# A change to a kernel

A Trainium2 kernel in raw Bass. Each change is traced through the code before it is run; then its result is given, and at the end why.

## The inputs

The reference program's inputs, by name, type and shape:

~~~text
x: float32 [4, 1024, 512]
cond_1024: float32 [4, 512]
L0_cond_ln_g: float32 [512]
L0_cond_ln_b: float32 [512]
L0_cond_Wg: float32 [512, 512]
L0_cond_bg: float32 [512]
L0_cond_Wb: float32 [512, 512]
L0_cond_bb: float32 [512]
L0_cond_Wqkv: float32 [1536, 512]
L0_cond_bqkv: float32 [1536]
L0_cond_Wp: float32 [512, 512]
L0_cond_bp: float32 [512]
L0_cond_W1: float32 [2048, 512]
L0_cond_b1: float32 [2048]
L0_cond_W2: float32 [512, 2048]
L0_cond_b2: float32 [512]
~~~

## The kernel

This version passes the check below. Parts that the changes do not touch are left out, as marked.

~~~python
from contextlib import ExitStack
import concourse.bass as bass
from concourse import mybir
ALU = mybir.AluOpType
ACT = mybir.ActivationFunctionType
AX = mybir.AxisListType
F32 = mybir.dt.float32
FR = mybir.dt.float32r
F16 = mybir.dt.float16
BF16 = mybir.dt.bfloat16
EPS = 1e-05
SPLIT = [(0, 0), (0, 1), (1, 0)]
PROJECTED = {(0, "start"): [(0, 0, 0, 6)], (1, "start"): [(1, 0, 0, 6)],
             (2, "mid"): [(2, 0, 0, 6)], (2, "end"): [(2, 1, 0, 6)]}
for _fill in range(3, 10):
    PROJECTED[4 * _fill - 8, "end"] = [(_fill, 0, 0, 6)]
    PROJECTED[4 * _fill - 6, "mid"] = [(_fill, 1, 0, 3)]
# ... lines 18 to 25 left out
PAIR_ADD_STEP = {0: 2, 2: 3, 4: 0, 6: 1}
# ... lines 27 to 40 left out
def conditioned_attention(nc, x, cond, ln_g, ln_b, Wg, bg, Wb, bb, Wqkv, bqkv, Wp, bp, out):
    B, N, D = x.shape
    HD = 32
    H = D // HD
    DC = D // 128
    NV = B * H
    NT = B * N // 128
    ITERS = NV // 4
    PAIRS = NT // 2
    LEAD = N // 256 + 1
    QW = N // 4
    ROOT = float(D) ** 0.5
    SLOTS = 8
    LAST_TILES = PAIRS - LEAD
    FIRST_OUTS = H // 4
    END = ITERS - FIRST_OUTS
# ... lines 57 to 71 left out
    with ExitStack() as ctx:
        def sb(name, shape, dt=F32):
            return ctx.enter_context(nc.sbuf_tensor(name, shape, dt))
        def sem(name):
            return ctx.enter_context(nc.semaphore(name))
# ... lines 77 to 79 left out
        ps_s = ctx.enter_context(nc.psum_tensor("ps_s", [128, 512], F32))
# ... lines 81 to 100 left out
        o_stage = sb("o_stage", [128, 2, 512])
# ... lines 102 to 127 left out
        fin_rcp = p32[:, 1, 0:QW]
# ... lines 129 to 157 left out
        pair_added = sem("pair_added")
        sum_done = sem("sum_done")
        o_taken = sem("o_taken")
        s_taken = sem("s_taken")
# ... lines 162 to 179 left out
        out_hi = sem("out_hi")
        out_lo = sem("out_lo")
        out_projected = sem("out_projected")
        out_summed = sem("out_summed")
        out_stat = sem("out_stat")
        out_pool = sem("out_pool")
        y_out = [sem(f"y_out{s}") for s in range(2)]
        acc_in = [sem(f"acc_in{e}") for e in range(2)]
        acc_ready = sem("acc_ready")
        pre_in = [sem(f"pre_in{a}") for a in range(2)]
        pre_normed = sem("pre_normed")
        pre_high = sem("pre_high")
        pre_low = sem("pre_low")
# ... lines 193 to 198 stand in the diff
        fin_lo = sem("fin_lo")
        fin_projected = sem("fin_projected")
        fin_stat = sem("fin_stat")
        fin_pow = sem("fin_pow")
        fin_scaled = sem("fin_scaled")
        fin_y = sem("fin_y")
        fin_act = sem("fin_act")
        fin_pool = sem("fin_pool")
        fin_ready = sem("fin_ready")
        fin_out = sem("fin_out")
        LAST = ITERS - 1
        LATE = END - 1
        PRE_LOAD_STEP = {11 + 2 * t: t for t in range(8)}
# ... lines 212 to 219 left out
        LATE_SUM_STEP = {9: 0, 11: 1}
# ... lines 221 to 230 left out
        def need(eng, semaphore, value):
            if not isinstance(value, int) or value > 0:
                eng.wait_ge(semaphore, value)
# ... lines 234 to 260 left out
        def ring_uses(i, s, k, last):
            uses = []
            for pos, ahead, item in ring_items(k):
# ... lines 264 to 266 left out
                uses.append((i + (s + ahead) // 4, (s + ahead) % 4, item,
                             A_LEAD + 17 * (4 * i + s) + pos - gone, (A_LEAD + 17 * s + pos) % 2))
            return uses
# ... lines 270 to 273 left out
        W_BANK = [ps_st[:, 0, :], ps_st[:, 1, :], ps_st[:, 2, :], ps_s[:]]
        LEAD_BANK = W_BANK + [ps_st[:, 0, :], ps_st[:, 1, :], ps_w[:], ps_o[:]]
        LEAD_BEFORE = [4 - 8, 5 - 8, 2 - 8, 3 - 8, 0, 1, 6 - 8, 7 - 8]
# ... lines 277 to 282 left out
        FIN_BANK = [ps_st[:, 0, :], ps_st[:, 1, :], ps_st[:, 2, :], ps_a[:, 0, :], ps_a[:, 1, :], ps_w[:], ps_s[:], ps_o[:]]
        RING_ALL = max(use[3] for s in range(4) for k in range(8) for use in ring_uses(LAST, s, k, True)) + 1
        block = ctx.enter_context(nc.Block())
        @block.sync
        def _(sp):
# ... lines 288 to 315 left out
            def at_tile(tiles, T):
                per = N // 128
                part = tiles[bass.ds(T // per, 1), bass.ds(T % per, 1)]
# ... lines 319 to 352 left out
            def store_att(v, s):
                slot = s % 2
                sp.wait_ge(o_taken, v + 1)
                for e in range(4):
                    sp.dma_start(att_heads[bass.ds(v, 1), e].rearrange("v d n -> (v d) n"),
                                 o_stage[HD * e:HD * e + HD, slot, 0:QW]).then_inc(att_out[slot], 16)
            def store_sums(v, s):
                slot = s % 2
                sp.wait_ge(s_taken, v + 1)
                for e in range(4):
                    sp.dma_start(sum_t[HD * e:HD * e + HD, s, :], o_stage[HD * e:HD * e + 1, slot, QW:2 * QW]
# ... lines 364 to 387 left out
            def load_pre(t):
# ... lines 389 to 391 left out
                    sp.wait_ge(out_normed, 2 * LATE + a + 1 + OUT_BEFORE)
                else:
                    sp.wait_ge(pre_low, t - 1)
                if t == 0:
                    sp.wait_ge(rcp_out, 16 * LAST + ONE)
                sp.dma_start(att_t[:, a, 0:DC - 1], at_tile(att_tiles, 2 * END + t)[:, 0:DC - 1]).then_inc(pre_in[a], 16)
                per = N // 128
                T = 2 * END + t
                part = rcp_tiles[T // per:T // per + 1, T % per:T % per + 1, :, 0:DC - 1]
                for s in range(4):
                    sp.dma_start(scale_t[32 * s:32 * s + 32, a, 0:DC - 1],
                                 part[:, :, s].rearrange("b t c n -> (b t) c n").to_broadcast([32, DC - 1, 128])
# ... lines 404 to 410 stand in the diff
            sp.wait_ge(ln_pool, 8)
            load_gain(gq_s, gq_in, 1)
            for a in range(2):
                load_x(1, a)
            with sp.Fori(0, LEAD - 2) as p:
                for fill in range(2, 6):
                    store_rows(p, fill, lead=True)
                sp.wait_ge(ln_pool, 8 * p + 16)
                load_gain(gq_s, gq_in, p + 2)
                for a in range(2):
                    load_x(p + 2, a)
                for a in range(2):
# ... lines 423 to 445 left out
            def iteration(i, tiles, norms, outs, first=False, last=False, gather=False):
                pair = i - FIRST_OUTS
                for s in range(4):
                    u = 4 * i + s
                    for k in range(8):
                        step = 8 * s + k
                        if step == 0:
# ... lines 453 to 457 left out
                            wait_pairs(i + LEAD if tiles else PAIRS)
                        if k == 1 and not (last and s > 0):
                            need(sp, st_ready, 16 * u)
                            load_stacks(u + 3, (s + 3) % 4)
                        if k == 4 and not (first and s == 0) and not (last and s > 0):
                            store_att(u - 1, (s + 3) % 4)
                        if k == 4 and not (last and s > 0):
                            need(sp, pv_done, 4 * u)
# ... lines 466 to 470 left out
                        elif k == 7 and not (first and s == 0):
                            store_sums(u - 1, (s + 3) % 4)
                        if outs and step == RESIDUAL_LOAD_STEP:
                            for a in range(2):
                                load_residual(pair, a)
                        if step == RECIP_STORE_STEP and not first:
# ... lines 477 to 484 left out
                        if gather and step in ACC_LOAD_STEP:
# ... lines 486 to 488 left out
                        if outs and step == OUT_LOAD_STEP and not last:
# ... lines 490 to 495 left out
                        if tiles:
# ... lines 497 to 501 left out
            iteration(0, True, True, False, first=True)
            with sp.Fori(1, FIRST_OUTS) as i:
                iteration(i, True, True, False)
            with sp.Fori(FIRST_OUTS, LAST_TILES - 1) as i:
                iteration(i, True, True, True)
            iteration(LAST_TILES - 1, True, False, True)
            iteration(LAST_TILES, False, False, True, gather=True)
            with sp.Fori(LAST_TILES + 1, ITERS - 1) as i:
                iteration(i, False, False, True)
            iteration(ITERS - 1, False, False, True, last=True)
            for half in range(2):
                sp.wait_ge(fin_normed, half + 1)
                for e in range(2):
                    sp.dma_start(fin_t[3 * HD:4 * HD, e * QW + half * 128:e * QW + half * 128 + 128],
                                 o_stage[HD * e:HD * e + HD, 1, half * 128:half * 128 + 128]).then_inc(fin_in[half], 16)
# ... lines 517 to 524 left out
        def _(pe):
# ... lines 526 to 554 left out
            def stage(pair, fill, part, lead=False, lo=0, hi=6):
                bank = bank_of(fill, lead)
                if part == 0 and lo == 0:
                    before = LEAD_BEFORE[fill] if lead else fill - 1
                    pe.wait_ge(tile_ev, 8 * pair + before + 1 + PAIR_BEFORE)
# ... lines 560 to 587 left out
            def a_item(g, s, item, m, parity):
                v = 4 * g + s
                need(pe, a_used, m - 1)
                if item == 16:
                    pe.wait_ge(max_chain, 3 * v + 1)
                    pe.transpose(ps_a[0:8, parity, 0:128], neg_max[:, s % 2, :], f_ident).then_inc(a_ready, 1)
                    return
                t, half = item // 2, item % 2
                if item == 0:
                    pe.wait_ge(qk_in[s], 96 * g + 96)
                pe.matmul(ps_a[:, parity, :], q_stack[0:96, s, t * 128:(t + 1) * 128],
                          k_stack[0:96, s, half * 512:(half + 1) * 512], start=True, stop=True).then_inc(a_ready, 1)
            def turned_scores(g, s, k, e):
# ... lines 601 to 605 left out
                need(pe, exp_done, 64 * g + 16 * s + ST_AFTER[2 * k + e] + 1)
                pe.matmul(ps_st[:, ST_BANK[2 * k + e], :], k_stack[0:98, s, k * 128:(k + 1) * 128],
                          q_stack[0:98, s, e * 512:(e + 1) * 512], start=True, stop=True).then_inc(st_ready, 1)
            def weighted(g, s, k):
                v = 4 * g + s
                if k == 0:
# ... lines 612 to 614 left out
                    need(pe, o_taken, v)
                if k % 2 == 0:
                    pe.wait_ge(exp_done, 64 * g + 16 * s + 2 * k + 4)
                for e in range(4):
                    mm = pe.matmul(ps_o[HD * e:HD * e + HD, 0:QW], v_head[:, s, k, :], p32[:, k, e * QW:(e + 1) * QW],
# ... lines 620 to 622 left out
            def pair_sums(g, s, j):
                v = 4 * g + s
                if j == 0:
                    need(pe, s_taken, v)
                pe.wait_ge(pair_added, 16 * g + 4 * s + j + 1)
                for e in range(4):
                    mm = pe.matmul(ps_s[HD * e:HD * e + HD, 0:QW], root_s[:], p32[:, 2 * j + 1, e * QW:(e + 1) * QW],
                                   start=(j == 0), stop=(j == 3))
                mm.then_inc(sum_done, 1)
            def slab_sums(g, s, j):
                v = 4 * g + s
                if j == 0:
                    pe.wait_ge(s_taken, v)
                for k in (2 * j, 2 * j + 1):
                    for e in range(4):
                        mm = pe.matmul(ps_s[HD * e:HD * e + HD, 0:QW], root_s[:], p32[:, k, e * QW:(e + 1) * QW],
                                       start=(k == 0), stop=(k == 7))
                mm.then_inc(sum_done, 1)
            def fin_part(n):
                t = FIN_ORDER[n]
                pe.wait_ge(fin_lo, t % 2 + 1)
                rows = slice(t * 128, (t + 1) * 128)
                for m, (left, rp) in enumerate(((fin_high, 0), (fin_high, 1), (fin_low, 0))):
                    mm = pe.matmul(FIN_BANK[n], left[:, rows], wp_s[:, rp, DC - 1, :], start=False, stop=(m == 2))
# ... lines 647 to 658 left out
            for a in range(2):
                stage(0, a, 0, lead=True)
            with pe.Fori(0, LEAD - 1) as p:
                for fill in range(2, 8):
                    for part in range(2):
                        stage(p, fill, part, lead=True)
                for a in range(2):
                    stage(p + 1, a, 0, lead=True)
            for step in range(LEAD_STEPS):
                for m in range(*LEAD_SPAN.get(step, (0, 0))):
                    v, item = lead_item(m)
                    a_item(0, v, item, m, m % 2)
                if step in LEAD_STAGE:
# ... lines 672 to 678 stand in the diff
                        step = 8 * s + k
                        uses = ring_uses(i, s, k, last)
                        def project(at):
                            if last:
                                if at == "end" and step in LATE_MM_STEP:
                                    for part in range(2):
                                        out_part(pair, LATE_MM_STEP[step], part)
                                if at == "end" and step in PRE_MM_STEP:
                                    pre_part(PRE_MM_STEP[step])
                                return
                            for fill, part, lo, hi in PROJECTED.get((step, at), ()):
                                if fill < 8 and tiles:
                                    if fill == 0 and outs:
                                        pe.wait_ge(out_summed, 2 * pair + ONE)
                                    stage(i + LEAD, fill, part, lo=lo, hi=hi)
                                elif fill >= 8 and outs:
                                    if (fill, part, lo) == (8, 0, 0):
# ... lines 696 to 734 stand in the diff
                                a_item(*use)
                        project("last")
            iteration(0, True, False, first=True)
            with pe.Fori(1, FIRST_OUTS) as i:
                iteration(i, True, False)
# ... lines 740 to 752 stand in the diff
                    pe.wait_ge(exp_done, 16 * NV)
                if n == 3:
                    pe.wait_ge(a_used, RING_ALL)
                if n == 6:
                    pe.wait_ge(fin_normed, 2)
                    for m in range(2):
                        fin_part(m)
                pe.matmul(FIN_BANK[n], f_ident, acc[t], start=True, stop=False)
            for m in range(2, 8):
                fin_part(m)
        @block.scalar
        def _(act):
            for c in range(len(chunks)):
# ... lines 766 to 772 left out
                nc.scalar.activation(dst, bank, ACT.Copy).then_inc(w_high, 1)
                if c == NG - 1:
                    act.wait_ge(cond_turned, 1)
                    nc.scalar.activation(condT[:].rearrange("p c n -> p (c n)"), ps_w[:, 0:4 * DC], ACT.Copy
                                         ).then_inc(cond_ready, 1)
            act.wait_ge(s_bias, 64)
            def tile_high(pair, fill, lead=False):
                bank = bank_of(fill, lead)
                act.wait_ge(tile_mm, 8 * pair + fill + 1)
                if fill < 2:
                    nc.scalar.activation(hT_s[:, 0, :, fill * 128:(fill + 1) * 128],
                                         bank.rearrange("p (c n) -> p c n", c=DC), ACT.Copy).then_inc(tile_hi, 1)
                    return
                w, half = (fill - 2) // 2, fill % 2
                act.wait_ge(qk_out[half], 64 * pair + (0 if lead else 32 * w) + ONE)
                for c in range(2):
                    high = nc.scalar.activation(qk_slot(fill, 0, lead)[:, c * 256:(c + 1) * 256], bank[:, c * 256:(c + 1) * 256],
                                                ACT.Identity, bias=bqk_s[:, 2 * half + c, w:w + 1])
                high.then_inc(tile_hi, 1)
            def out_high(pair, a):
                act.wait_ge(out_normed, 2 * pair + a + 1 + OUT_BEFORE)
                act.wait_ge(out_projected, 2 * (pair - 1) + a + 1 + OUT_BEFORE)
                nc.scalar.activation(oT_s[:, a, 0], att_t[:, a], ACT.Copy).then_inc(out_hi, 1)
            def take_out(v, s, end=False):
                act.wait_ge(pv_done, 4 * v + 4)
                if not (isinstance(v, int) and v < 2):
                    act.wait_ge(att_out[s % 2], ATT_LAST if end else 128 * (v // 2))
# ... lines 800 to 806 stand in the diff
                    act.wait_ge(out_projected, 2 * LATE + t + 1 + OUT_BEFORE)
# ... lines 808 to 820 stand in the diff
                tile_high(0, a, lead=True)
            with act.Fori(0, LEAD - 1) as p:
                for fill in range(2, 6):
                    tile_high(p, fill, lead=True)
                for a in range(2):
# ... lines 826 to 832 stand in the diff
                    fill = TAKEN_AT.get(step) if tiles else None
                    if first and step == 2:
                        for half in range(2):
# ... lines 836 to 845 stand in the diff
                    highs = LATE_HIGH_STEP if last else OUT_HIGH_STEP
                    if outs and step in highs:
                        out_high(pair, highs[step])
                    if last and step in PRE_HIGH_STEP:
                        pre_split(PRE_HIGH_STEP[step])
            iteration(0, True, False, first=True)
            with act.Fori(1, FIRST_OUTS) as i:
                iteration(i, True, False)
# ... lines 854 to 860 stand in the diff
                act.wait_ge(fin_normed, half + 1)
                for e in range(2, 4):
                    nc.scalar.dma_start(fin_t[3 * HD:4 * HD, e * QW + half * 128:e * QW + half * 128 + 128],
                                        o_stage[HD * e:HD * e + HD, 1, half * 128:half * 128 + 128]).then_inc(fin_in[half], 16)
            for half in range(2):
                for slot in range(2):
                    act.wait_ge(att_out[slot], ATT_LAST + 64 * (1 - slot))
                act.wait_ge(fin_in[half], 64)
                parts = [rows.rearrange("p (e h n) -> p e h n", h=2, n=128)[:, :, half] for rows in (fin_high, fin_t)]
                nc.scalar.activation(parts[0], parts[1], ACT.Copy).then_inc(fin_hi, 1)
            for n, t in enumerate(FIN_ORDER):
                if n in ACT_TILES:
                    act.wait_ge(fin_scaled, ACT_TILES.index(n) + 1)
                    nc.scalar.activation(acc[t], FIN_BANK[n], ACT.Identity, scale=fin_std[:, n, 1:2], bias=fin_nb[:, n:n + 1])
                    nc.scalar.activation(fin_copy[ACT_TILES.index(n)], FIN_BANK[n], ACT.Copy).then_inc(fin_act, 1)
        @block.vector
        def _(dve):
            V = nc.vector
            V.memset(root_s[:], ROOT)
            V.memset(k_stack[96:98, :, :].bitcast(F32), 1.0).then_inc(ones_set, 1)
            dve.wait_ge(s_bias, 64)
            for half in range(2):
                V.tensor_copy(bv_s[:, half * 256:(half + 1) * 256],
                              bias_stage[half].rearrange("p (d w) -> p d w", w=3)[:, :, 2]).then_inc(bv_ready, 1)
            def stats(rows, bn, mv, done):
                V.bn_stats(bn, rows)
                dve.drain()
                V.bn_aggr(mv, bn).then_inc(done, 1)
            def tile_stats(pair, a):
                dve.wait_ge(x_in[a], 16 * pair + 16)
                need(dve, ln_pool, 8 * (pair - 1) + 4 * a + 4)
# ... lines 892 to 896 left out
            V.tensor_tensor(small4[0], ps_a[0:4, 0, :], small4[3], ALU.add).then_inc(gain_chain, 1)
            V.tensor_tensor(small4[4], ps_a[0:4, 1, :], small4[4], ALU.add).then_inc(gain_chain, 1)
            dve.wait_ge(gain_chain, 2)
            V.tensor_tensor(small4[3], small4[0], small4[1], ALU.mult).then_inc(gain_chain, 1)
            V.tensor_tensor(small4[2], small4[0], small4[2], ALU.mult).then_inc(gain_chain, 1)
            dve.wait_ge(gain_chain, 4)
            V.tensor_tensor(small4[4], small4[4], small4[2], ALU.add).then_inc(gain_chain, 1)
            for c in range(NG, len(chunks)):
# ... lines 905 to 908 left out
                rows = slice(part * 128, (part + 1) * 128)
                V.tensor_tensor(both[:, 1, :, rows], bank, both[:, 0, :, rows].bitcast(F32), ALU.subtract
                                ).then_inc(w_low, 1)
            dve.wait_ge(bv_ready, 2)
            def take(pair, fill, lead=False):
                bank = bank_of(fill, lead)
                if fill < 2:
                    dve.wait_ge(tile_hi, 6 * pair + fill + 1)
                    high, low = (hT_s[:, e, :, fill * 128:(fill + 1) * 128] for e in range(2))
                    V.tensor_tensor(low, bank.rearrange("p (c n) -> p c n", c=DC), high.bitcast(F32), ALU.subtract
                                    ).then_inc(tile_ev, 1)
                elif fill < 6:
                    w, half = (fill - 2) // 2, fill % 2
                    dve.wait_ge(tile_hi, 6 * pair + fill + 1)
                    for c in range(2):
                        cols = slice(c * 256, (c + 1) * 256)
                        rest = V.scalar_tensor_tensor(out=qk_slot(fill, 1, lead)[:, cols], in0=bank[:, cols],
# ... lines 926 to 929 left out
                else:
# ... lines 931 to 933 left out
                    V.tensor_tensor(v_parts[:, a, :, :], bank.rearrange("p (h d) -> p h d", h=H),
                                    bv_s[:].rearrange("p (h d) -> p h d", h=H), ALU.add).then_inc(tile_ev, 1)
            def recips(i):
# ... lines 937 to 939 left out
                V.reciprocal(rcp_t[:], sum_t[:]).then_inc(rcp_done, 1)
            def out_sum(pair, a):
                P = 2 * pair + a
                dve.wait_ge(out_projected, P + 1 + OUT_BEFORE)
                dve.wait_ge(res_ready, P + 1)
                dve.wait_ge(out_pool, 10 * pair + ONE)
                V.tensor_tensor(h1_t[:, a, :], ps_w[:], res_t[:, a, :], ALU.add).then_inc(out_summed, 1)
            def out_stats(P, a):
                dve.wait_ge(out_summed, P + 1 + ONE)
                stats(h1_t[:, a, :], obn_t[:, a, :], omv_t[:, a, :], out_stat)
            def pre_sum(t):
                dve.wait_ge(pre_projected, t + 1)
                if t == 0:
# ... lines 953 to 964 stand in the diff
                dve.wait_ge(att_out[1], ATT_LAST)
                for half in range(2):
                    cols = slice(half * 128, half * 128 + 128)
                    V.reciprocal(fin_rcp[:, cols], ps_s[:, cols]).then_inc(fin_chain, 1)
                for half in range(2):
                    cols = slice(half * 128, half * 128 + 128)
                    dve.wait_ge(fin_chain, 4 + half)
                    V.tensor_tensor(o_stage[:, 1, cols], ps_o[:, cols], fin_rcp[:, cols], ALU.mult).then_inc(fin_normed, 1)
                for half in range(2):
                    dve.wait_ge(fin_hi, half + 1)
                    low, full, high = [rows.rearrange("p (e h n) -> p e h n", h=2, n=128)[:, :, half]
                                       for rows in (fin_low, fin_t, fin_high)]
                    V.tensor_tensor(low, full, high.bitcast(F32), ALU.subtract).then_inc(fin_lo, 1)
            def fin_stats(n):
                dve.wait_ge(fin_projected, n + 1)
                V.bn_stats(fin_bn[:, n, :], FIN_BANK[n])
                dve.drain()
                V.bn_aggr(fin_mv[:, n, :], fin_bn[:, n, :]).then_inc(fin_stat, 1)
            def fin_rows(n):
                t = FIN_ORDER[n]
                dve.wait_ge(fin_pow, n // 2 + 1)
                if n in ACT_TILES:
                    V.tensor_tensor(fin_nb[:, n:n + 1], fin_std[:, n, 0:1], fin_std[:, n, 1:2], ALU.mult).then_inc(fin_scaled, 1)
                    return
                V.scalar_tensor_tensor(out=acc[t], in0=FIN_BANK[n], scalar=fin_std[:, n, 0:1], in1=gq_s[:, 0, :],
                                       op0=ALU.add, op1=ALU.mult).then_inc(fin_chain, 1)
                done = 6 + n - sum(m < n for m in ACT_TILES)
                dve.wait_ge(fin_chain, done)
                V.scalar_tensor_tensor(out=acc[t], in0=acc[t], scalar=fin_std[:, n, 1:2], in1=FIN_BANK[n],
                                       op0=ALU.mult, op1=ALU.add).then_inc(fin_y, 1)
            def ring_item(s, item, m, parity):
                dve.wait_ge(a_ready, m + 1)
                V.tensor_reduce(half_max[:, s % 2, item:item + 1], ps_a[:, parity, :], AX.X, ALU.max).then_inc(a_used, 1)
            def ring_row(g, s, m, parity):
                dve.wait_ge(a_ready, m + 1)
                need(dve, row_in[s % 2], 64 * g + 32 * (s // 2))
                row = ps_a[0:8, parity, 0:128]
                V.tensor_copy(max_rows[:, s % 2, 0, :], row).then_inc(max_chain, 1)
                dve.wait_ge(max_chain, 12 * g + 3 * s + 2)
                V.tensor_tensor(max_rows[:, s % 2, 1, :], row, max_rows[:, s % 2, 0, :].bitcast(F32), ALU.subtract
# ... lines 1005 to 1007 left out
            def max_negated(g, s, m_last):
                dve.wait_ge(a_used, m_last + 1)
                V.tensor_reduce(neg_max[:, s % 2, :], half_max[:, s % 2, :].rearrange("p (t h) -> p t h", h=2), AX.X, ALU.max,
# ... lines 1011 to 1013 left out
            with dve.Fori(0, LEAD - 1) as p:
# ... lines 1015 to 1034 left out
            def iteration(i, tiles, norms, outs, first=False, last=False):
                pair = i - FIRST_OUTS
                for s in range(4):
                    for k in range(8):
                        step = 8 * s + k
                        uses = ring_uses(i, s, k, last)
                        def ring(some):
                            for g, sa, item, m, parity in some:
                                if item == 16:
                                    ring_row(g, sa, m, parity)
                                else:
                                    ring_item(sa, item, m, parity)
                        split = None if last and s == 3 else (i + (s + 1) // 4, (s + 1) % 4)
                        fill = TAKEN_AT.get(step)
                        sums = [fill - 8] if fill in (8, 9) else []
                        if last:
                            sums = [LATE_SUM_STEP[step]] if step in LATE_SUM_STEP else []
                        ring(uses[:1])
                        if tiles and fill in (0, 1):
                            take(i + LEAD, fill)
                        ring(uses[1:])
                        if split and k == 3:
                            max_negated(*split, A_LEAD + 17 * (4 * i + s) + 7)
                        if tiles and fill in range(2, 8):
                            take(i + LEAD, fill)
                        if step == RECIP_STEP and not first:
                            recips(i - 1)
                        if outs:
                            for a in sums:
                                out_sum(pair, a)
                                if last:
# ... lines 1066 to 1072 stand in the diff
                        if outs and step in OUT_STATS_STEP and not last:
                            a = OUT_STATS_STEP[step]
                            out_stats(2 * pair + a, a)
            iteration(0, True, True, False, first=True)
            with dve.Fori(1, FIRST_OUTS) as i:
                iteration(i, True, True, False)
            with dve.Fori(FIRST_OUTS, LAST_TILES - 1) as i:
                iteration(i, True, True, True)
            iteration(LAST_TILES - 1, True, False, True)
            with dve.Fori(LAST_TILES, ITERS - 1) as i:
                iteration(i, False, False, True)
            iteration(ITERS - 1, False, False, True, last=True)
            last_norm()
# ... lines 1086 to 1093 left out
        def _(pool):
# ... lines 1095 to 1116 left out
            def norm_scale(pair, a):
                pool.wait_ge(ln_stat, 2 * pair + a + 1)
                need(pool, tile_mm, 8 * (pair - 1) + a + 1)
                power(mv_t[:, a, :], std_t[:, a, :], ln_pool)
                G.tensor_scalar(h_tile[:, a, :], x_tile[:, a, :], std_t[:, a, 0:1], std_t[:, a, 1:2], ALU.add, ALU.mult
                                ).then_inc(ln_pool, 1)
            def norm_gain(pair, a):
# ... lines 1124 to 1126 left out
                G.tensor_tensor(h, h, gq_s[:, 0, :], ALU.mult).then_inc(ln_pool, 1)
                pool.wait_ge(ln_pool, 8 * pair + 4 * a + 3)
                G.tensor_tensor(h, h, gq_s[:, 1, :], ALU.add).then_inc(ln_pool, 1)
            def out_norm(pair, a):
                pool.wait_ge(att_in[a], 16 * pair + 16)
                pool.wait_ge(scale_in[a], 64 * pair + 64)
                G.tensor_tensor(att_t[:, a], att_t[:, a], scale_t[:, a], ALU.mult).then_inc(out_normed, 1)
# ... lines 1134 to 1139 left out
            def out_scale(pair, a, count, gains=None):
# ... lines 1141 to 1144 left out
                G.tensor_scalar(y, h1_t[:, a, :], ostd_t[:, a, 0:1], ostd_t[:, a, 1:2], ALU.add, ALU.mult
# ... lines 1146 to 1148 left out
                G.tensor_tensor(y, y, go_s[:, 0, :], ALU.mult).then_inc(out_pool, 1)
# ... lines 1150 to 1156 left out
                G.dma_start(out_rows[bass.ds((2 * pair + a) * 128, 128), :], y).then_inc(y_out[a], 16)
            def acc_add(t):
                pool.wait_ge(acc_in[t // 4], 64)
                G.tensor_tensor(acc[t], acc[t], bp_s[:], ALU.add).then_inc(acc_ready, 1)
            def pre_norm(t):
                pool.wait_ge(pre_in[t % 2], 80 * (t // 2) + 80)
                rows = att_t[:, t % 2, 0:DC - 1]
                G.tensor_tensor(rows, rows, scale_t[:, t % 2, 0:DC - 1], ALU.mult).then_inc(pre_normed, 1)
            def pre_rest(t):
                pool.wait_ge(pre_high, t + 1)
                both = oT_s[:, t % 2, :, 0:DC - 1]
                G.tensor_tensor(both[:, 1], att_t[:, t % 2, 0:DC - 1], both[:, 0].bitcast(F32), ALU.subtract).then_inc(pre_low, 1)
            def last_iteration(i):
# ... lines 1170 to 1181 stand in the diff
                        for a in range(2):
                            out_norm(LATE, a)
                    if step == 5:
                        for a in range(2):
                            out_low(LATE, a)
                    if step == 7:
                        finish_late(LATE - 1, 1)
                        for a in range(2):
                            residual(LATE, a)
                    if step == 11:
                        out_scale(LATE, 0, count)
                    if step in PRE_LOW_STEP:
                        pre_rest(PRE_LOW_STEP[step])
# ... lines 1195 to 1209 left out
            def fin_last(n, taken, count):
                t = FIN_ORDER[n]
                if n in ACT_TILES:
                    pool.wait_ge(fin_act, taken)
                    G.tensor_tensor(acc[t], acc[t], gq_s[:, 0, :], ALU.mult).then_inc(fin_pool, 1)
# ... lines 1215 to 1220 left out
            def pair_add(g, s, j):
                pool.wait_ge(pv_done, 16 * g + 4 * s + j + 1)
                G.tensor_tensor(p32[:, 2 * j + 1, :], p32[:, 2 * j, :], p32[:, 2 * j + 1, :], ALU.add).then_inc(pair_added, 1)
# ... lines 1224 to 1229 left out
            with pool.Fori(0, LEAD - 1) as p:
                for a in range(2):
                    norm(p + 1, a)
            for a in range(2):
                norm(LEAD, a)
            def finish_late(pair, part):
                count = 10 * pair + 5 + ONE
                if part == 0:
                    out_scale(pair, 1, count)
                else:
                    out_finish(pair, 1, count)
            def iteration(i, tiles, norms, outs, first=False, late=True, gather=False):
                pair = i - FIRST_OUTS
# ... lines 1243 to 1249 stand in the diff
                        elif not (first and s == 0):
                            pair_add(i - (s == 0), (s - 1) % 4, j)
                    if outs and late and step in LATE_STEP:
                        finish_late(pair - 1, LATE_STEP[step])
                    if norms and step in NORM_SCALE_STEP:
                        norm_scale(ahead + 1, NORM_SCALE_STEP[step])
                    if norms and step in NORM_GAIN_STEP:
                        norm_gain(ahead + 1, NORM_GAIN_STEP[step])
                    if gather and step in ACC_ADD_STEP:
                        acc_add(ACC_ADD_STEP[step])
                    if outs and step in RESIDUAL_STEP:
                        residual(pair, RESIDUAL_STEP[step])
                    if outs and step in OUT_NORM_STEP:
                        out_norm(pair, OUT_NORM_STEP[step])
                    if outs and step in OUT_LOW_STEP:
                        out_low(pair, OUT_LOW_STEP[step])
                    if outs and step in OUT_SCALE_STEP:
                        a = OUT_SCALE_STEP[step]
                        out_scale(pair, a, 10 * pair + 5 * a + ONE)
                    if outs and step in OUT_FINISH_STEP:
                        a = OUT_FINISH_STEP[step]
                        out_finish(pair, a, 10 * pair + 5 * a + ONE)
            iteration(0, True, True, False, first=True)
            with pool.Fori(1, FIRST_OUTS) as i:
                iteration(i, True, True, False)
            iteration(FIRST_OUTS, True, True, True, late=False)
            with pool.Fori(FIRST_OUTS + 1, LAST_TILES - 1) as i:
                iteration(i, True, True, True)
            iteration(LAST_TILES - 1, True, False, True)
            iteration(LAST_TILES, False, False, True, gather=True)
            with pool.Fori(LAST_TILES + 1, ITERS - 1) as i:
                iteration(i, False, False, True)
# ... lines 1282 to 1305 left out
~~~

## The check

Each version is built for the chip and then run in the instruction-level simulator with its race detector on. The run must end, and the outputs must be finite and agree with the reference within bounds. A version can fail by a data race, a semaphore race, a deadlock, NaN or inf, wrong values, a read of memory that it has not written, or a refusal by the build. The simulator fills memory that was never written with NaN and refuses most reads of bytes that still belong to an earlier tile.

## Change 1, to the kernel above

~~~diff
--- before.py
+++ after.py
@@ -193,6 +193,7 @@
         pre_projected = sem("pre_projected")
         pre_added = sem("pre_added")
         fin_chain = sem("fin_chain")
+        end_normed = sem("end_normed")
         fin_normed = sem("fin_normed")
         fin_in = [sem(f"fin_in{e}") for e in range(2)]
         fin_hi = sem("fin_hi")
@@ -404,7 +405,7 @@
                                  ).then_inc(pre_in[a], 16)
             def store_fin(v, s):
                 slot = s % 2
-                sp.wait_ge(s_taken, v + 1)
+                sp.wait_ge(end_normed, s + 1)
                 for e in range(4):
                     sp.dma_start(fin_t[HD * s:HD * s + HD, e * QW:(e + 1) * QW], o_stage[HD * e:HD * e + HD, slot, 0:QW]
                                  ).then_inc(att_out[slot], 16)
@@ -672,7 +673,7 @@
                     stage(LEAD - 1, *LEAD_STAGE[step], lead=True)
             for e in range(2):
                 turned_scores(0, 0, 0, e)
-            def iteration(i, tiles, outs, first=False, last=False):
+            def iteration(i, tiles, outs, first=False, last=False, turning=False):
                 pair = i - FIRST_OUTS
                 for s in range(4):
                     for k in range(8):
@@ -696,39 +697,42 @@
                                         pe.wait_ge(tile_ev, 8 * (i + LEAD + 1 if tiles else PAIRS) + PAIR_BEFORE)
                                     out_part(pair, fill - 8, part, lo=lo, hi=hi)
                         project("start")
+                        for use in uses[:1]:
+                            a_item(*use)
                         after = (i, s, k + 1) if k < 7 else (i + (s + 1) // 4, (s + 1) % 4, 0)
                         if last and (s, k) == (3, 7):
                             after = None
                         if after:
                             turned_scores(*after, 0)
-                        for use in uses[:1]:
+                        project("mid")
+                        for use in uses[1:2]:
                             a_item(*use)
-                        project("mid")
                         if after:
                             turned_scores(*after, 1)
-                        for use in uses[1:2]:
-                            a_item(*use)
                         if last:
                             for use in uses[2:]:
                                 a_item(*use)
                         before = (i - (s == 0), (s - 1) % 4)
                         if k % 2:
                             behind = not (first and s == 0)
-                            if last and k == 7 and s >= 2:
-                                for j in range(2):
-                                    slab_sums(i, s, j)
-                            elif last and s == 3:
-                                if k < 5:
-                                    slab_sums(*before, (k + 3) // 2)
-                            elif k == 7:
+                            paired = tiles or (turning and s == 0 and k < 7)
+                            if paired and k == 7:
                                 pair_sums(i, s, 0)
-                            elif behind:
+                            elif paired and behind:
                                 pair_sums(*before, (k + 1) // 2)
                             for j in (k - 3, k - 2):
                                 if j >= 0:
                                     weighted(i, s, j)
                                 elif behind:
                                     weighted(*before, j + 8)
+                            if turning and s == 0 and k == 7:
+                                for j in (0, 1):
+                                    slab_sums(i, s, j)
+                            elif turning and s == 1 and k == 1:
+                                for j in (2, 3):
+                                    slab_sums(*before, j)
+                            elif not paired:
+                                slab_sums(*(before if k == 1 else (i, s)), (k - 3) // 2 % 4)
                         project("end")
                         if not last:
                             for use in uses[2:]:
@@ -740,13 +744,13 @@
             with pe.Fori(FIRST_OUTS, LAST_TILES - 1) as i:
                 iteration(i, True, True)
             iteration(LAST_TILES - 1, True, True)
-            with pe.Fori(LAST_TILES, ITERS - 1) as i:
+            iteration(LAST_TILES, False, True, turning=True)
+            with pe.Fori(LAST_TILES + 1, ITERS - 1) as i:
                 iteration(i, False, True)
             iteration(ITERS - 1, False, True, last=True)
             for k in range(6, 8):
                 weighted(ITERS - 1, 3, k)
-            for j in (2, 3):
-                slab_sums(ITERS - 1, 3, j)
+            slab_sums(ITERS - 1, 3, 3)
             pe.wait_ge(pre_added, 8)
             for n, t in enumerate(FIN_ORDER):
                 if n == 0:
@@ -800,7 +804,7 @@
                 nc.scalar.activation(o_stage[:, s % 2, 0:QW], ps_o[:, 0:QW], ACT.Copy).then_inc(o_taken, 1)
             def take_sums(v, s):
                 act.wait_ge(sum_done, 4 * v + 4)
-                nc.scalar.activation(o_stage[0:97, s % 2, QW:2 * QW], ps_s[0:97, 0:QW], ACT.Copy).then_inc(s_taken, 1)
+                nc.scalar.activation(o_stage[:, s % 2, QW:2 * QW], ps_s[:, 0:QW], ACT.Copy).then_inc(s_taken, 1)
             def pre_split(t):
                 act.wait_ge(pre_normed, t + 1)
                 if t < 2:
@@ -808,13 +812,13 @@
                 else:
                     act.wait_ge(pre_projected, t - 1)
                 nc.scalar.activation(oT_s[:, t % 2, 0, 0:DC - 1], att_t[:, t % 2, 0:DC - 1], ACT.Copy).then_inc(pre_high, 1)
-            def exps(i, step, direct=False):
+            def exps(i, step, paired):
                 n, k = 64 * i + 2 * step, step % 8
                 freed = 16 * i + 4 * (step // 8) + k // 2 - 3
                 for e in range(2):
                     act.wait_ge(st_ready, n + e + 1)
                     if e == 0:
-                        need(act, sum_done if k % 2 or direct else pair_added, freed)
+                        need(act, pair_added if paired and k % 2 == 0 else sum_done, freed)
                     nc.scalar.activation(p32[:, k, e * 512:(e + 1) * 512], ps_st[:, ST_BANK[2 * k + e], :], ACT.Exp
                                          ).then_inc(exp_done, 1)
             for a in range(2):
@@ -826,7 +830,7 @@
                     tile_high(p + 1, a, lead=True)
             for fill in range(2, 6):
                 tile_high(LEAD - 1, fill, lead=True)
-            def iteration(i, tiles, outs, first=False, last=False):
+            def iteration(i, tiles, outs, first=False, last=False, turning=False):
                 pair = i - FIRST_OUTS
                 for step in range(32):
                     s, k = step // 8, step % 8
@@ -836,10 +840,11 @@
                             act.wait_ge(qk_out[half], 64 * LEAD + ONE)
                     if fill in (0, 1):
                         tile_high(i + LEAD, fill)
-                    exps(i, step, direct=last and s == 3)
+                    paired = tiles or (turning and s == 0)
+                    exps(i, step, paired)
                     if k == 2 and not (first and s == 0):
                         take_out(4 * i + s - 1, (s + 3) % 4, end=last and s == 3)
-                    if k == 6 and not (first and s == 0) and not (last and s > 0):
+                    if k == (6 if paired else 2) and not (first and s == 0):
                         take_sums(4 * i + s - 1, (s + 3) % 4)
                     if fill in (2, 3, 4, 5):
                         tile_high(i + LEAD, fill)
@@ -854,7 +859,8 @@
             with act.Fori(FIRST_OUTS, LAST_TILES - 1) as i:
                 iteration(i, True, True)
             iteration(LAST_TILES - 1, True, True)
-            with act.Fori(LAST_TILES, ITERS - 1) as i:
+            iteration(LAST_TILES, False, True, turning=True)
+            with act.Fori(LAST_TILES + 1, ITERS - 1) as i:
                 iteration(i, False, True)
             iteration(ITERS - 1, False, True, last=True)
             for half in range(2):
@@ -953,12 +959,12 @@
                     dve.wait_ge(acc_ready, 8)
                 V.tensor_tensor(acc[t], ps_w[:], acc[t], ALU.add).then_inc(pre_added, 1)
             def end_norm(v, s):
-                dve.wait_ge(sum_done, 4 * v + 4)
-                V.reciprocal(ps_s[:, 0:QW], ps_s[:, 0:QW]).then_inc(fin_chain, 1)
+                dve.wait_ge(o_taken, v + 1)
+                dve.wait_ge(s_taken, v + 1)
+                rows, sums = o_stage[:, s % 2, 0:QW], o_stage[:, s % 2, QW:2 * QW]
+                V.reciprocal(sums, sums).then_inc(fin_chain, 1)
                 dve.wait_ge(fin_chain, s + 1)
-                dve.wait_ge(o_taken, v + 1)
-                rows = o_stage[:, s % 2, 0:QW]
-                V.tensor_tensor(rows, ps_s[:, 0:QW], rows, ALU.mult).then_inc(s_taken, 1)
+                V.tensor_tensor(rows, rows, sums, ALU.mult).then_inc(end_normed, 1)
             def last_norm():
                 dve.wait_ge(pv_done, 4 * NV)
                 dve.wait_ge(sum_done, 4 * NV)
@@ -1066,7 +1072,7 @@
                                     out_stats(2 * pair + a, a)
                         if last and step in PRE_ADD_STEP:
                             pre_sum(PRE_ADD_STEP[step])
-                        if last and s > 0 and k == (4 if s == 3 else 6):
+                        if last and s > 0 and k == 4:
                             end_norm(4 * i + s - 1, s - 1)
                         if norms and step in LN_STEP:
                             tile_stats(i + LEAD + 1, LN_STEP[step])
@@ -1170,12 +1176,6 @@
                 count = 10 * LATE + ONE
                 for step in range(32):
                     s, k = step // 8, step % 8
-                    if k in PAIR_ADD_STEP:
-                        j = PAIR_ADD_STEP[k]
-                        if j < 2 and s < 2:
-                            pair_add(i, s, j)
-                        elif j >= 2 and s < 3:
-                            pair_add(i - (s == 0), (s - 1) % 4, j)
                     if step == 1:
                         finish_late(LATE - 1, 0)
                     if step == 3:
@@ -1243,7 +1243,7 @@
                 ahead = i + LEAD
                 for step in range(32):
                     s, k = step // 8, step % 8
-                    if k in PAIR_ADD_STEP:
+                    if k in PAIR_ADD_STEP and (tiles or (gather and s == 0 and k < 4)):
                         j = PAIR_ADD_STEP[k]
                         if j < 2:
                             pair_add(i, s, j)
~~~

### Trace

1. Hunks in order.
- `end_normed`: new semaphore.
- `store_fin`: waits on `end_normed` at s+1 in place of `s_taken` at v+1.
- PE `iteration`: gains `turning`. The ring's `a_item` calls move ahead of `turned_scores`. `pair_sums` and `slab_sums` (bank `ps_s`, buffer `p32`, semaphore `sum_done`) are re-chosen per step.
- PE loop: `LAST_TILES` is peeled as turning, and the tail keeps one `slab_sums`.
- `take_sums`: copies 128 partitions instead of 97.
- `exps`: picks `pair_added` or `sum_done` by `paired`.
- ACT `iteration`: `take_sums` at k 6 or 2, now also in the last iteration. The ACT loop is peeled likewise.
- `end_norm`: works in `o_stage` and no longer in `ps_s`, and signals `end_normed`. It is called at k = 4.
- Pool: pair adds are removed from the last iteration and from non-tile iterations, except the first two steps of the gather one.

2. Do the `sum_done` counts still come to four per v, in order? On tile iterations, k = 7 gives j = 0, and k = 1, 3, 5 of the next s give `(k + 1) // 2` = 1, 2, 3. In the turning iteration at s = 0, `paired` holds for k = 1, 3, 5, which finishes v = 4i-1. At k = 7 `paired` is false and `slab_sums(i, 0, 0)` and `(i, 0, 1)` run. At s = 1, k = 1, `slab_sums(*before, 2)` and 3 run. From s = 1, k = 3 the formula `(k - 3) // 2 % 4` gives 0, 1, 2 at k = 3, 5, 7, and -1 % 4 = 3 at k = 1 with `before`. In the last iteration s = 3, k = 7 gives j = 2, and the tail adds `slab_sums(ITERS - 1, 3, 3)`. Four each, none doubled, so `sum_done` reaches 4·NV.

3. Do the pool's adds match the PE's `pair_sums`? In `PAIR_ADD_STEP`, k = 4, 6 are j = 0, 1 of the current v, and k = 0, 2 are j = 2, 3 of the one before. Iteration LAST_TILES-1, s = 3 adds j = 0, 1 for v = 4·LAST_TILES-1. The gather iteration with `s == 0 and k < 4` adds j = 2, 3. PE waits at k = 1, 3, 5 ask `pair_added` for j = 1, 2, 3 of that v, the last being 16·LAST_TILES. No later wait asks `pair_added` for more: PE calls `pair_sums` only when paired, and `exps` uses it only for paired even k. The highest such `exps` request is k = 6, s = 0: 16i + 3 - 3 = 16i, which is met.

4. Can `exps` overwrite a slab of `p32` that is still being read? Unpaired, slab k waits for `sum_done` at 4v + k//2 - 3, which is j = k//2 of v-1, and `slab_sums` j reads slabs 2j and 2j+1. The other reader is `weighted`. At each odd k the loop issues `weighted` k-3 and k-2 before the slab sums: 0, 1 at k = 3 before j = 0; 6, 7 at k = 1 before j = 3. At the turning point `weighted` 4, 5 precede j = 0, 1, and `weighted` 6, 7 precede j = 2, 3. The Trainium skill's TensorE page says matmuls start and complete in program order, so `sum_done` covers those earlier reads. For v = 4·LAST_TILES in the turning iteration the previous v was paired. Even slabs wait for the add that reads them, itself behind `pv_done`; odd slabs wait for `sum_done`.

5. Does `slab_sums` read exponentials that are not yet written? `weighted` at even k waits for `exp_done` at 64g+16s+2k+4, covering slabs k and k+1, and it sits earlier on PE. For the tail, `weighted(…, 6)` asks for 16 exps of that s. Closed.

6. Deadlock at the changeover? ACT at s = 1, k = 0 and 1 needs j = 0 of v = 4i; k = 2, 3 need j = 1; both are issued by PE at s = 0, k = 7. ACT at k = 4..7 needs j = 2, 3, issued at s = 1, k = 1. At s = 0, k = 7 PE waits for `s_taken` at 4i, from `take_sums(4i-1)` at ACT s = 0, k = 6, which needs `pair_sums` j = 3 at PE k = 5. PE at s = 1, k = 3 waits for `s_taken` at 4i+1: ACT takes it at s = 1, k = 2, needing only slabs from PE k = 1. A middle unpaired trip repeats this: take at k = 2, j = 0 at k = 3. No cycle there.

7. Deadlock from moving the ring? `a_item` waits for `a_used` at m-1, the item two places back. With two items a step, `uses[0]` at step t needs DVE's first ring item of t-1, and `uses[1]` its second. DVE's work before those is the rest of t-2, plus a `take` of fill 0 or 1 at t-1. Those need ACT up to `exps(t-2)` and a `tile_high` that precedes `exps(t-1)`. Scores for step t-1 are issued by PE at t-2, and only scores for t+1 are now delayed. Order of `a_item` against `project` is unchanged: start, first item, mid, second item. `ST_AFTER` and `ring_items` are left out, but nothing printed ties an earlier ring item to the delayed scores.

8. Is the wider `take_sums` reading written PSUM? Each sum writes `ps_s[HD * e:HD * e + HD, 0:QW]` for e = 0..3, all 128 partitions. Its target is `o_stage[:, slot, QW:2 * QW]`. Earlier stores from that slot are drained by the preceding `take_out` wait `128 * (v // 2)`, and ACT is strict FIFO. The next PE write waits for `s_taken`, so ACT's read and the PE write do not meet in the bank.

9. The last iteration: `end_norm(4i+s-1, s-1)` runs at s = 1, 2, 3, k = 4, after `o_taken` and `s_taken` at v+1, both raised by ACT at k = 2. Slot (s-1)%2 equals ACT's (s+3)%4 %2. The in-place reciprocal is followed by a wait on `fin_chain` at 1, 2, 3, and that wait separates the two VectorE instructions. Both tensor inputs of the multiply start at partition 0 in SBUF, so the quadrant hang on the Trainium skill's VectorE page does not arise. `fin_chain` still gains three here, matching `4 + half`.

10. Can slot 0 be overwritten under `end_norm`? At s = 3 `take_out(…, end=True)` waits for `att_out[0]` at `ATT_LAST`. The final waits `ATT_LAST + 64 * (1 - slot)` fit one `store_fin` on slot 0 by then. That store waits for `end_normed` 1, after the multiply, so `take_sums` behind it is ordered too. `last_norm` similarly waits for `att_out[1]`. The call of `store_fin` is left out; its rows `HD * s` with part 3 filled separately fit s = 0..2, hence `end_normed` 1, 2, 3.

11. Does PE at s = 3, k = 3 close a loop? It waits for `s_taken` behind that `take_out`, hence `store_fin` 0, hence `end_norm` at step 12. ACT `take_sums` for it is at step 10 and PE's sums at step 9. All precede step 27. `s_taken` now has one incrementing engine, ACT, for every v.

12. Do removed pool adds carry another order? Printed pool work has its own waits (`att_in`, `scale_in`, `pre_in`, `pre_high`, `acc_in`). The guard of `sum_t` against `recips` is left out; SP's store stays at k = 7.

13. No fault is found. The riskiest new access is `exps` overwriting `p32` at the turn from paired to slab sums. It is closed by `need(act, pair_added if paired and k % 2 == 0 else sum_done, freed)` with the matching PE order. The forecast is a pass, with residual risk in the unseen step tables.

Verdict before the run: it passes the check (chance of passing: 85 in 100).

### Result

The version passed the check. It also gave the right result on a Trainium2 chip.

## Why change 1 passed

A near version deadlocked:

~~~text
DeadlockException: Deadlock detected!
simulate(): machine quiescent with 41 timeline(s) still parked — deadlock:
  core 0 I-10370: parked on SemWait { wait: SyncWait { sync_type: semaphore, id: 135, ant_name: Some("st_ready"), wait_mode: sem_ge_imm, wait_value: Some(987), wait_reg: None }, receive_overhead_ns: 4 }
  core 0 I-12498: parked on SemWait { wait: SyncWait { sync_type: semaphore, id: 132, ant_name: Some("a_ready"), wait_mode: sem_ge_imm, wait_value: Some(1071), wait_reg: None }, receive_overhead_ns: 7 }
[cut]
~~~

From that version to this one:

~~~diff
--- before.py
+++ after.py
@@ -194,4 +194,5 @@
         pre_added = sem("pre_added")
         fin_chain = sem("fin_chain")
+        end_normed = sem("end_normed")
         fin_normed = sem("fin_normed")
         fin_in = [sem(f"fin_in{e}") for e in range(2)]
@@ -405,5 +406,5 @@
             def store_fin(v, s):
                 slot = s % 2
-                sp.wait_ge(s_taken, v + 1)
+                sp.wait_ge(end_normed, s + 1)
                 for e in range(4):
                     sp.dma_start(fin_t[HD * s:HD * s + HD, e * QW:(e + 1) * QW], o_stage[HD * e:HD * e + HD, slot, 0:QW]
@@ -804,5 +805,5 @@
             def take_sums(v, s):
                 act.wait_ge(sum_done, 4 * v + 4)
-                nc.scalar.activation(o_stage[0:97, s % 2, QW:2 * QW], ps_s[0:97, 0:QW], ACT.Copy).then_inc(s_taken, 1)
+                nc.scalar.activation(o_stage[:, s % 2, QW:2 * QW], ps_s[:, 0:QW], ACT.Copy).then_inc(s_taken, 1)
             def pre_split(t):
                 act.wait_ge(pre_normed, t + 1)
@@ -844,5 +845,5 @@
                     if k == 2 and not (first and s == 0):
                         take_out(4 * i + s - 1, (s + 3) % 4, end=last and s == 3)
-                    if k == (6 if paired else 2) and not (first and s == 0) and not (last and s > 0):
+                    if k == (6 if paired else 2) and not (first and s == 0):
                         take_sums(4 * i + s - 1, (s + 3) % 4)
                     if fill in (2, 3, 4, 5):
@@ -959,10 +960,10 @@
                 V.tensor_tensor(acc[t], ps_w[:], acc[t], ALU.add).then_inc(pre_added, 1)
             def end_norm(v, s):
-                dve.wait_ge(sum_done, 4 * v + 4)
-                V.reciprocal(ps_s[:, 0:QW], ps_s[:, 0:QW]).then_inc(fin_chain, 1)
+                dve.wait_ge(o_taken, v + 1)
+                dve.wait_ge(s_taken, v + 1)
+                rows, sums = o_stage[:, s % 2, 0:QW], o_stage[:, s % 2, QW:2 * QW]
+                V.reciprocal(sums, sums).then_inc(fin_chain, 1)
                 dve.wait_ge(fin_chain, s + 1)
-                dve.wait_ge(o_taken, v + 1)
-                rows = o_stage[:, s % 2, 0:QW]
-                V.tensor_tensor(rows, ps_s[:, 0:QW], rows, ALU.mult).then_inc(s_taken, 1)
+                V.tensor_tensor(rows, rows, sums, ALU.mult).then_inc(end_normed, 1)
             def last_norm():
                 dve.wait_ge(pv_done, 4 * NV)
~~~

The delicate place is PE's `pe.wait_ge(s_taken, v)` in `slab_sums`. In the last iteration it now comes at k = 3, while `end_norm` runs at k = 4.

In the near version `end_norm` itself raised `s_taken`, and `take_sums` was barred there by `not (last and s > 0)`. At s = 1, k = 3 PE waits for `s_taken` at 61. VectorE reaches that increment only in step 12, after `ring(uses[:1])` and `ring(uses[1:])`. Those wait for `a_ready` from PE's step 12, which is behind the blocked `slab_sums`.

The message fits. `st_ready` 987 is 64·15 + 2·13 + 0 + 1, the first score of step 13, which PE issues in step 12. The `a_ready` wait at 1071 is likely VectorE's ring item of step 12; `A_LEAD` is left out, and PE's own line is cut.

The line that keeps it right is `take_sums` at `k == (6 if paired else 2)`, no longer barred. ScalarE raises `s_taken` at step 10 from sums finished at step 9. `end_norm` then works in `o_stage` and signals `end_normed`.

The original kernel was protected by placement: `end_norm` at k = 6 or 4, PE's first `s_taken` wait at k = 7.

The rule, from the code: an engine must not wait for an increment queued behind work that needs its own later instructions.

The trace in hindsight. The forecast was right. Steps 6, 9 and 11 decided it: ScalarE takes the sums at k = 2, ahead of PE's k = 3. Step 6 ran this only for turning and middle trips and step 11 only for s = 3, so the last iteration's s = 1 wait, where the near version stopped, was never run by hand; step 13 ranked the `p32` overwrite first instead.

One false wording, step 1: "except the first two steps of the gather one". The adds kept are at steps 0 and 2. Its "now also in the last iteration" is loose too: the old bar `not (last and s > 0)` already let s = 0 of that iteration through.

Step 7's premise "two items a step" is not exact: `17 * (4 * i + s)` gives 17 items to 8 steps and `uses[2:]` is printed, so some step has more than two; how `ring_items` spreads them is left out. Steps 8 and 10 rested on left-out `store_sums` increments and `ATT_LAST`. The result settles these doubts for the simulator run; the chip's right result is separate evidence.

To carry over. When a buffer-free wait on one engine moves earlier in a step, find which engine raises it and check that the increment is not queued behind work that needs the waiting engine's later instructions, in the last iteration too.
